# A change to a kernel

A Trainium2 kernel in Tile for eight cores. Each change is traced through the code before it is run; then its result is given, and at the end why.

## The reference

~~~python
import numpy as np
import jax
import jax.numpy as jnp
def _softmax(x, axis=-1):
    return jax.nn.softmax(x, axis=axis)
def _gelu(x):
    return jax.nn.gelu(x, approximate=True)
def _silu(x):
    return jax.nn.silu(x)
def _sigmoid(x):
    return jax.nn.sigmoid(x)
def _layernorm(x, axis=-1, eps=1e-05):
    m = jnp.mean(x, axis=axis, keepdims=True)
    v = jnp.var(x, axis=axis, keepdims=True)
    return (x - m) / jnp.sqrt(v + eps)
def _scatter_add(tgt, idx, src, axis=0):
    return tgt.at[idx].add(src)
def _segment_sum(src, seg, n):
    return jax.ops.segment_sum(src, seg, n)
kernel_name = 'mk_xattn_seq_d1_seqx_r8_24beea'
def setup_float32(seed: int=0):
    np.random.seed(seed)
    _w = jnp.asarray
    def _rec_inputs():
        import jax
        import jax.numpy as jnp
        _rk = jax.random.key(0)
        x = -0.000719 + 1.001 * jax.random.normal(jax.random.fold_in(_rk, 1), (4, 256, 160), jnp.float32)
        _lenS = 256 - jax.random.randint(jax.random.fold_in(_rk, 7), (4,), 0, max(1, 256 // 4) + 1, jnp.int32)
        _lenS2 = 1601 - jax.random.randint(jax.random.fold_in(_rk, 8), (4,), 0, max(1, 1601 // 4) + 1, jnp.int32)
        _ctx_2048P = jax.random.normal(jax.random.fold_in(_rk, 11), (4, 16, 256), jnp.float32)
        _ctx_2048c = jax.random.dirichlet(jax.random.fold_in(_rk, 511), 0.3 * jnp.ones((16,), jnp.float32), (4, 1601))
        _ctx_2048t = jnp.einsum('bsk,bkd->bsd', _ctx_2048c, _ctx_2048P)
        _ctx_2048t = _ctx_2048t * jax.lax.rsqrt(jnp.mean(jnp.square(_ctx_2048t)) + 1e-12) * 0.953939
        ctx_2048 = 0.00257118 + 0.99863 * (_ctx_2048t + 0.3 * jax.random.normal(jax.random.fold_in(_rk, 611), (4, 1601, 256), jnp.float32))
        fside_S_0 = jax.random.uniform(jax.random.fold_in(_rk, 12), (256,), jnp.float32, 0.0, 0.999706)
        return (x, ctx_2048, fside_S_0)
    x, ctx_2048, fside_S_0 = _rec_inputs()
    def _L0_xattn_setup():
        import jax, jax.numpy as jnp
        import numpy as np
        HEADS = 20
        NUM_TOKENS = 4
        IP_SCALE = 1.0
        SEM_SCALE = 0.5
        RESCALE = 1.0
        EPS = 1e-12
        def _l2norm(x, axis=-1):
            n = jnp.sqrt(jnp.sum(x * x, axis=axis, keepdims=True))
            return x / jnp.maximum(n, EPS)
        key = jax.random.key(0)
        ks = jax.random.split(key, 10)
        B, S, C = (2, 128, 160)
        T, E = (81, 256)
        inp = {'hidden_states': jax.random.normal(ks[0], (B, S, C), jnp.float32), 'encoder_hidden_states': jax.random.normal(ks[1], (B, T, E), jnp.float32), 'spatial_mask': jax.random.uniform(ks[2], (S,), jnp.float32), 'W_q': jax.random.normal(ks[3], (C, C), jnp.float32) * C ** (-0.5), 'W_k': jax.random.normal(ks[4], (E, C), jnp.float32) * E ** (-0.5), 'W_v': jax.random.normal(ks[5], (E, C), jnp.float32) * E ** (-0.5), 'W_k_ip': jax.random.normal(ks[6], (E, C), jnp.float32) * E ** (-0.5), 'W_v_ip': jax.random.normal(ks[7], (E, C), jnp.float32) * E ** (-0.5), 'W_out': jax.random.normal(ks[8], (C, C), jnp.float32) * C ** (-0.5), 'b_out': jnp.zeros((C,), jnp.float32)}
        return inp
    _L0_xattn_all = _L0_xattn_setup()
    _L0_xattn_in = {k: v for k, v in _L0_xattn_all.items() if k in ('W_q', 'W_k', 'W_v', 'W_k_ip', 'W_v_ip', 'W_out', 'b_out')}
    del _L0_xattn_all
    return {'x': x, 'ctx_2048': ctx_2048, 'fside_S_0': fside_S_0, 'L0_xattn_W_q': _L0_xattn_in['W_q'], 'L0_xattn_W_k': _L0_xattn_in['W_k'], 'L0_xattn_W_v': _L0_xattn_in['W_v'], 'L0_xattn_W_k_ip': _L0_xattn_in['W_k_ip'], 'L0_xattn_W_v_ip': _L0_xattn_in['W_v_ip'], 'L0_xattn_W_out': _L0_xattn_in['W_out'], 'L0_xattn_b_out': _L0_xattn_in['b_out']}
def reference_float32(x, ctx_2048, fside_S_0, L0_xattn_W_q, L0_xattn_W_k, L0_xattn_W_v, L0_xattn_W_k_ip, L0_xattn_W_v_ip, L0_xattn_W_out, L0_xattn_b_out):
    import jax
    import jax.numpy as jnp
    def _L0_xattn_ref(hidden_states, encoder_hidden_states, spatial_mask, W_q, W_k, W_v, W_k_ip, W_v_ip, W_out, b_out):
        import jax, jax.numpy as jnp
        import numpy as np
        HEADS = 20
        NUM_TOKENS = 4
        IP_SCALE = 1.0
        SEM_SCALE = 0.5
        RESCALE = 1.0
        EPS = 1e-12
        def _l2norm(x, axis=-1):
            n = jnp.sqrt(jnp.sum(x * x, axis=axis, keepdims=True))
            return x / jnp.maximum(n, EPS)
        B, S, C = hidden_states.shape
        H = HEADS
        Dh = C // H
        attn_scale = Dh ** (-0.5)
        residual = hidden_states
        text_ehs = encoder_hidden_states[:, :-NUM_TOKENS]
        ip_ehs = encoder_hidden_states[:, -NUM_TOKENS:]
        def heads(x):
            return x.reshape(B, -1, H, Dh).transpose(0, 2, 1, 3)
        q = heads(hidden_states @ W_q)
        k_t = heads(text_ehs @ W_k)
        v_t = heads(text_ehs @ W_v)
        scores_t = jnp.einsum('bhsd,bhtd->bhst', q, k_t) * attn_scale
        probs_t = jax.nn.softmax(scores_t, axis=-1)
        text_out = jnp.einsum('bhst,bhtd->bhsd', probs_t, v_t)
        text_out = text_out.transpose(0, 2, 1, 3).reshape(B, S, C)
        k_ip = heads(ip_ehs @ W_k_ip)
        v_ip = heads(ip_ehs @ W_v_ip)
        attn_scores = jnp.einsum('bhsd,bhnd->bhsn', q, k_ip) * attn_scale
        qsem = jnp.einsum('bhst,bte->bhse', probs_t, text_ehs)
        qsem = _l2norm(qsem)
        ip_n = _l2norm(ip_ehs)
        sem = jnp.einsum('bhse,bne->bhsn', qsem, ip_n)
        sem = jax.lax.stop_gradient(sem)
        fused = attn_scores + SEM_SCALE * sem
        probs_ip = jax.nn.softmax(fused, axis=-1)
        probs_ip = probs_ip * spatial_mask[None, None, :, None]
        ip_out = jnp.einsum('bhsn,bhnd->bhsd', probs_ip, v_ip)
        ip_out = ip_out.transpose(0, 2, 1, 3).reshape(B, S, C)
        out = text_out + IP_SCALE * ip_out
        out = out @ W_out + b_out
        out = out + residual
        return out / RESCALE
    x = _L0_xattn_ref(x, ctx_2048, fside_S_0, L0_xattn_W_q, L0_xattn_W_k, L0_xattn_W_v, L0_xattn_W_k_ip, L0_xattn_W_v_ip, L0_xattn_W_out, L0_xattn_b_out)
    return x
_drawn_inputs = setup_float32
def setup_float32(seed=0):
    import zlib
    import numpy as np
    out = dict(_drawn_inputs(seed))
    spreads = {'L0_xattn_b_out': (0.0, 0.1)}
    factors = {}
    for name, (base, spread) in spreads.items():
        noise = np.random.default_rng([zlib.crc32(name.encode()), seed]).standard_normal(out[name].shape)
        drawn = base * np.exp(spread * noise) if base else spread * noise
        out[name] = jnp.asarray(drawn.astype(out[name].dtype))
    for name, factor in factors.items():
        out[name] = (out[name] * factor).astype(out[name].dtype)
    return out
def setup_inputs():
    return {k: jnp.asarray(v).astype(jnp.bfloat16) for k, v in setup_float32(0).items()}
def reference(**inputs):
    out = reference_float32(**{k: v.astype(jnp.float32) for k, v in inputs.items()})
    return jax.tree.map(lambda v: v.astype(jnp.bfloat16), out)
~~~

## The kernel

This version passes the check below. Parts that the changes do not touch are left out, as marked.

~~~python
import numpy as np
import concourse.bass as bass
import concourse.tile as tile
from concourse import mybir
from concourse.libnrt import PhysicalAddress, get_dma_mask_from_physical, logical_to_physical_core_id
BF = mybir.dt.bfloat16
F32 = mybir.dt.float32
AF = mybir.ActivationFunctionType
OP = mybir.AluOpType
AX = mybir.AxisListType
NG, NJ = 5, 3
NQ = 3
W = 280
UW = 269
SCALE = 8.0 ** -0.5
LN_SCALE = float(2.0 ** 20)
PRE = "fffff a f a a f a f a f a 2 aaa 2 a 2 a 2 3 a 2 aaa 3 3"
POST = ("2 3 3", "3 2", "2 3 3")
LIMIT = 60.0
def input_shard_spec():
    b = ("core_a", "core_b")
    return {"x": (b, None, None), "ctx_2048": (b, None, None),
            "L0_xattn_W_q": (None, "hbm"), "L0_xattn_W_k": (None, "hbm"), "L0_xattn_W_v": (None, "hbm"),
            "L0_xattn_W_k_ip": (None, "hbm"), "L0_xattn_W_v_ip": (None, "hbm"), "L0_xattn_W_out": ("hbm", None)}
def kernel(tc, ins, outs):
    nc = tc.nc
    out = outs[0]
    x, ctx, fs = ins["x"], ins["ctx_2048"], ins["fside_S_0"]
    wq, wk, wv = ins["L0_xattn_W_q"], ins["L0_xattn_W_k"], ins["L0_xattn_W_v"]
    wki, wvi = ins["L0_xattn_W_k_ip"], ins["L0_xattn_W_v_ip"]
    wo, bo = ins["L0_xattn_W_out"], ins["L0_xattn_b_out"]
    from contextlib import ExitStack
    with ExitStack() as es:
        sb = es.enter_context(tc.tile_pool(name="sb", bufs=1))
        wk_pool = es.enter_context(tc.tile_pool(name="wkp", bufs=2))
        ps = es.enter_context(tc.tile_pool(name="ps", bufs=1, space=bass.MemoryType.PSUM))
        vcopy, acopy, pcopy = nc.vector.tensor_copy, nc.scalar.copy, nc.gpsimd.tensor_copy
        def bank(shape, dt=F32, name="bk", tag="ub"):
            return ps.tile(shape, dt, name=name, tag=tag, bufs=2)
        EC = [sb.tile([128, 12, W], BF, name=f"EC{c}") for c in range(2)]
        main = ctx[0, 0:1536, :].rearrange("(p c) e -> p c e", c=12)
        eye = sb.tile([128, 128], BF, name="eye")
        m16 = sb.tile([128, 4, 4], F32, name="m16")
        maskt = sb.tile([128, 4], F32, name="maskt")
        MK = sb.tile([128, 4, 128], BF, name="MK")
        xt = sb.tile([128, 2, 160], BF, name="xt")
        WQ = sb.tile([80, 176], BF, name="WQ")
        WK = sb.tile([128, 176], BF, name="WK")
        WVI = sb.tile([128, 2, 84], BF, name="WVI")
        WKI = sb.tile([128, 176], BF, name="WKI")
        WVP = sb.tile([128, 2, 80], BF, name="WVP")
        WOT = sb.tile([80, 160], BF, name="WOT")
        WW = sb.tile([121, 160], BF, name="WW")
        m80 = sb.tile([80, 10], F32, name="m80")
        eyeh = sb.tile([128, 128], BF, name="eyeh")
        fsb = sb.tile([128, 2], BF, name="fsb")
        tl = sb.tile([65, 256], BF, name="tl")
        ET5 = sb.tile([128, 5, W], BF, name="ET5")
        warm = sb.tile([128, 512], BF, name="warm")
        ones = sb.tile([128, 128], BF, name="ones")
        ET_ = mybir.EngineType
# ... lines 62 to 64 left out
        nc.vector.memset(warm[:], 0.0)
        nc.vector.memset(eye[:], 1.0)
        nc.vector.memset(m16[:], 1.0)
        nc.gpsimd.affine_select(eye[:], eye[:], [[-1, 128]], OP.is_equal, 0.0, base=0, channel_multiplier=1)
        nc.gpsimd.affine_select(m16[:], m16[:], [[-8, 4], [-32, 4]], OP.is_ge, 0.0, base=0, channel_multiplier=1)
        nc.gpsimd.affine_select(m16[:], m16[:], [[8, 4], [32, 4]], OP.is_ge, 0.0, base=7, channel_multiplier=-1)
        nc.vector.tensor_reduce(maskt[:], m16[:], AX.X, OP.add)
        vcopy(MK[:], maskt[:].unsqueeze(2).to_broadcast([128, 4, 128]))
        nc.sync.dma_start(out=xt[:], in_=x[0, :, :].rearrange("(i b k) c -> k i b c", b=2, k=2))
        nc.scalar.dma_start(out=EC[0][:, 0:4, 8:264], in_=main[:, 0:4, :])
        nc.gpsimd.dma_start(out=tl[:], in_=ctx[0, 1536:1601, :])
# ... lines 76 to 80 left out
        for j in range(2):
            nc.sync.dma_start(out=ET5[64 * j:64 * j + 64, :, 8:264],
                              in_=ctx[0, 1536:1600, :].unsqueeze(1).to_broadcast([64, 5, 256]))
        nc.sync.dma_start(out=EC[1][:, :, 8:264], in_=main[:, :, :])
        for k in range(2):
            nc.sync.dma_start(out=fsb[64 * k:64 * k + 64], in_=fs[:].rearrange("(i b k) -> k i b", b=2, k=2)[k])
        nc.sync.dma_start(out=WW[120:121, :], in_=bo[:].rearrange("(a c) -> a c", a=1))
        nc.sync.dma_start(out=WKI[:, 0:160], in_=wki[:, :].rearrange("(p a) c -> p (a c)", a=2))
        nc.sync.dma_start(out=WVP[:], in_=wvi[:, :].rearrange("(p a) c -> p a c", a=2))
        nc.sync.dma_start(out=WOT[:], in_=wo[:, :])
        nc.sync.dma_start(out=WW[40:120, :], in_=wo[:, :])
        nc.vector.memset(WQ[:, 160:176], 0.0)
        nc.vector.memset(WK[:, 160:176], 0.0)
# ... lines 94 to 98 left out
        nc.gpsimd.memset(m80[:], 1.0)
        nc.gpsimd.affine_select(m80[:], m80[:], [[-8, 10]], OP.is_ge, 0.0, base=0, channel_multiplier=1)
        nc.gpsimd.affine_select(m80[:], m80[:], [[8, 10]], OP.is_ge, 0.0, base=7, channel_multiplier=-1)
        nc.gpsimd.tensor_scalar(eyeh[:], eye[:], 0.5, None, OP.mult)
        lnb = sb.tile([128, 2], F32, name="lnb")
        nc.gpsimd.memset(lnb[:, 0:1], 1e-30)
        nc.gpsimd.memset(lnb[:, 1:2], float(0.5 * np.log(LN_SCALE)))
        def rsqrt(ap):
            nc.scalar.activation(ap, ap, AF.Ln, scale=LN_SCALE, bias=lnb[:, 0:1])
            nc.scalar.activation(ap, ap, AF.Exp, scale=-0.5, bias=lnb[:, 1:2])
        wps = bank([128, 512], F32, "wps", "ua")
        def warmup(k, n):
            for _ in range(k):
                nc.tensor.matmul(wps[:, 0:n], warm[:, 0:128], warm[:, 0:n], start=True, stop=True)
        xT = sb.tile([80, 2, 256], BF, name="xT")
        QR = sb.tile([128, NQ, 256], BF, name="QR")
        QB = [sb.tile([128, 4, 128], BF, name=f"QB_{g}") for g in range(NG)]
        ETs = [sb.tile([128, 2, 4, 128], BF, name=f"ET_{s}") for s in range(NJ)]
        KG = sb.tile([128, NQ, NJ, 128], BF, name="KG")
        VT = sb.tile([128, 12, 84], BF, name="VT")
        def qquads(lo, hi, q_ps, copy=vcopy):
            for q in range(lo, hi):
                for a in range(2):
                    for r in range(4):
                        nc.tensor.matmul(q_ps[32 * r:32 * r + 32, q - lo, :], WQ[:, 80 * a + 32 * q:80 * a + 32 * q + 32],
                                         xT[:, a, :], start=(a == 0), stop=(a == 1), tile_position=(0, 32 * r),
                                         skip_group_check=True)
            return lambda: copy(QR[:, lo:hi, :], q_ps)
        def qmask(g):
            q, m = g // 2, 2 * (g % 2)
            for j in range(2):
                nc.vector.tensor_scalar(QB[g][:].rearrange("p (b j) s -> p b j s", b=2)[:, :, j],
                                        QR[:, q, :].rearrange("p (b s) -> p b s", b=2), maskt[:, m + j:m + j + 1], None, OP.mult)
        def transposes(s, tps, engs, halves=(0, 1)):
            for eh in halves:
                for c in range(4):
                    nc.tensor.transpose(tps[eh][:, c, :], EC[0][:, 4 * s + c, 8:264].rearrange("p (e a) -> p a e", a=2)[:, eh, :], eye[:])
            for eh in halves:
                if engs[eh]:
                    engs[eh](ETs[s][:, eh], tps[eh])
        def kproj(s, q0, q1, copy, tag):
            kp = bank([128, q1 - q0, 128], F32, "kp", tag)
            for q in range(q0, q1):
                for eh in range(2):
                    for r in range(4):
                        nc.tensor.matmul(kp[32 * r:32 * r + 32, q - q0, :], WK[:, 80 * eh + 32 * q:80 * eh + 32 * q + 32],
                                         ETs[s][:, eh, r, :], start=(eh == 0), stop=(eh == 1),
                                         tile_position=(0, 32 * r), skip_group_check=True)
            return lambda: copy(KG[:, q0:q1, s, :], kp[:])
        def slots(e, c0, c1):
            ap = EC[e][:, c0:c1, :]
            return bass.AP(tensor=ap.tensor, offset=ap.offset, ap=[ap.ap[0], [W, c1 - c0], [UW, 2], [1, 8]])
        def vproj(c0, tag):
            vp = bank([128, 2, 84], F32, "vp", tag)
            for i in range(2):
                c = c0 + i
                for eh in range(2):
                    nc.tensor.matmul(vp[:, i, :], ETs[c // 4][:, eh, c % 4, :], WVI[:, eh, :],
                                     start=(eh == 0), stop=(eh == 1))
            def evac():
                vcopy(VT[:, c0:c0 + 2, :], vp[:])
                fill_v(0, c0, c0 + 2)
                fill_ip(0, c0, c0 + 2)
            return evac
        def fill_v(g, c0=0, c1=12):
            pcopy(slots(g % 2, c0, c1), VT[:, c0:c1, 16 * g:16 * g + 16].rearrange("p c (k d) -> p c k d", k=2))
        def fill_ip(c, c0=0, c1=12):
            pcopy(EC[c][:, c0:c1, 265:269], VT[:, c0:c1, 80:84])
        PT, PTT, UB = {}, {}, {}
        def scores(g, s):
            sc = ps.tile([128, 4, 512], F32, name="sc", tag="sc", bufs=1)
            for r in range(4):
                nc.tensor.matmul(sc[:, r, :], KG[32 * r:32 * r + 32, g // 2, s, :],
                                 QB[g][32 * r:32 * r + 32].rearrange("p h s -> p (h s)"),
                                 start=True, stop=True, tile_position=(32 * r, 0))
            pt = wk_pool.tile([128, 4, 4, 128], BF, name="pt", tag="pt", bufs=7)
            nc.scalar.activation(pt[:].rearrange("p r h s -> p r (h s)"), sc[:], AF.Exp, scale=SCALE)
            PT[g, s] = pt
        def ubank(g, j):
            if (g, j) in UB:
                return UB[g, j], False
            UB[g, j] = bank([128, 512], F32, f"ub{j}", "ua" if j < 2 else "ub")
            return UB[g, j], True
        def umain(g, s, heads, stop=False):
            for j in heads:
                ub, first = ubank(g, j)
                e = EC[g % 2]
                o = 0 if j % 2 == 0 else 8
                for c in range(4):
                    nc.tensor.matmul(ub[:, 0:UW], PT[g, s][:, c, j, :], e[:, 4 * s + c, o:o + UW],
                                     start=(first and c == 0), stop=(stop and c == 3))
        def utail(g, heads, stops=()):
            first = {u: ubank(g, u)[1] for u in heads}
            for u in heads:
                j, bk = u % 2, u // 2
                nc.tensor.matmul(UB[g, u][:, 0:UW], PTT["t"][64 * j:64 * j + 61, g, 128 * bk:128 * bk + 128],
                                 ET5[64 * j:64 * j + 61, g, 8 * j:8 * j + UW],
                                 start=first[u], stop=u in stops, tile_position=(64 * j, 0))
# ... lines 197 to 210 left out
        ETT = sb.tile([128, 2, 65], BF, name="ETT")
# ... lines 212 to 231 left out
        def tails():
            sc = ps.tile([128, 4, 512], F32, name="sc", tag="sc", bufs=1)
            for g in range(NG):
                r, m = g % 4, 2 * (g % 2)
                nc.tensor.matmul(sc[:, r, 256 * (g // 4):256 * (g // 4) + 256],
                                 KTB[32 * r:32 * r + 32, g // 2, m:m + 2].rearrange("p j t -> p (j t)"),
                                 QR[32 * r:32 * r + 32, g // 2, :],
                                 start=True, stop=True, tile_position=(32 * r, 0))
            ptt = sb.tile([128, NG, 256], BF, name="ptt")
            nc.scalar.activation(ptt[:, 0:4], sc[:, :, 0:256], AF.Exp, scale=SCALE)
            nc.scalar.activation(ptt[:, 4], sc[:, 0, 256:512], AF.Exp, scale=SCALE)
            PTT["t"] = ptt
        KTS = sb.tile([128, NQ, 64], BF, name="KTS")
        KTB = sb.tile([128, NQ, 4, 64], BF, name="KTB")
        VTT = sb.tile([128, 80], BF, name="VTT")
# ... lines 247 to 275 left out
        KB = sb.tile([32, NQ, 4, 4], BF, name="KB")
        VB = sb.tile([80, 10, 4], BF, name="VB")
        SIP = sb.tile([128, 2, 12, 4], F32, name="SIP")
        Y = sb.tile([128, 2, 121], BF, name="Y")
        ipn = sb.tile([128, 4], F32, name="ipn")
        ipm = sb.tile([128, 4], F32, name="ipm")
        SIN = sb.tile([128, 2, 2, 4], F32, name="SIN")
        sq = sb.tile([128, 2, 4], BF, name="sq")
        nc.gpsimd.memset(Y[:, :, 120:121], 0.5)
        nc.gpsimd.tensor_tensor(sq[:], ETT[:, :, 61:65], ETT[:, :, 61:65], OP.mult)
        fsf = sb.tile([128, 2], F32, name="fsf")
# ... lines 287 to 307 left out
        def ip_setup2():
            (b,) = ipb
            sip = b[:, 64:160]
            for bk in range(2):
                for q in range(NQ):
                    nc.tensor.matmul(sip[:, 48 * bk + 16 * q:48 * bk + 16 * q + 16], QR[0:32, q, 128 * bk:128 * bk + 128],
                                     KB[:, q].rearrange("p j n -> p (j n)"), start=True, stop=True, skip_group_check=True)
            nc.vector.tensor_scalar(SIP[:].rearrange("p b h n -> p (b h n)"), sip, SCALE, None, OP.mult)
        def vo_setup():
            b = bank([128, 512], F32, "vo")
            nc.tensor.matmul(b[0:40, 0:160], VB[:].rearrange("p h n -> p (h n)"), WOT[:], start=True, stop=True)
            vcopy(WW[0:40, :], b[0:40, 0:160])
        kmx = sb.tile([128, NQ], F32, name="kmx")
        ktm = sb.tile([128, NQ], F32, name="ktm")
        qmx = sb.tile([128, NQ], F32, name="qmx")
        zz = sb.tile([128, NQ, 16], BF, name="zz")
        flag = sb.tile([1, 1], mybir.dt.int32, name="flag")
        def kbound(q):
            nc.vector.tensor_reduce(kmx[:, q:q + 1], KG[:, q].rearrange("p s t -> p (s t)"), AX.X, OP.max,
                                    apply_absolute_value=True)
        def qbound():
            nc.vector.tensor_reduce(ktm[:], KTS[:], AX.X, OP.max, apply_absolute_value=True)
            nc.vector.tensor_reduce(qmx[:], QR[:], AX.X, OP.max, apply_absolute_value=True)
        def bound():
            nc.vector.tensor_tensor(kmx[:], kmx[:], ktm[:], OP.max)
            nc.vector.tensor_tensor(kmx[:], kmx[:], qmx[:], OP.mult)
            nc.vector.tensor_tensor(zz[:], kmx[:].unsqueeze(2).to_broadcast([128, NQ, 16]),
                                    m16[:].rearrange("p j r -> p (j r)").unsqueeze(1).to_broadcast([128, NQ, 16]), OP.mult)
        def bound2():
            bd = bank([1, 40], F32, "bd", "ub")
            nc.tensor.matmul(bd[:], ones[:, 0:1], zz[:].rearrange("p q n -> p (q n)")[:, 0:40], start=True, stop=True)
            bm = sb.tile([1, 1], F32, name="bm")
            nc.vector.tensor_reduce(bm[:], bd[:], AX.X, OP.max)
            nc.vector.tensor_scalar(flag[:], bm[:], 4.0 * LIMIT / SCALE, None, OP.is_gt)
        US = {}
        def ucopy(g, pr):
            if pr == 0:
                US[g] = wk_pool.tile([128, 2, 1064], F32, name="us", tag="us", bufs=2)
            for j in (2 * pr, 2 * pr + 1):
                b = (j % 2) * UW
                vcopy(US[g][:, pr, b:b + UW], UB[g, j][:, 0:UW])
        def phase(*gens):
            gens = list(gens)
            while gens:
                for z in list(gens):
                    if next(z, 1):
                        gens.remove(z)
        def finalize(g, split=False):
# ... lines 356 to 360 left out
            rz = wk_pool.tile([128, 2, 2], F32, name="rz", tag="rz")
            nsq = wk_pool.tile([128, 2, 2], F32, name="nsq", tag="nsq")
            f = wk_pool.tile([128, 2, 2], F32, name="f", tag="f")
            fu = wk_pool.tile([128, 4, 4], F32, name="fu", tag="fu")
            mx = wk_pool.tile([128, 4], F32, name="mx", tag="mx")
            zi = wk_pool.tile([128, 4], F32, name="zi", tag="zi")
            f4 = fu[:].rearrange("p (a b) n -> p a b n", a=2)
            z4 = zi[:].rearrange("p (a b) -> p a b", a=2)
            if not split:
                nc.vector.reciprocal(rz[:], zv)
                yield 0
            for u in range(4):
                a, b = u // 2, u % 2
                if split and b == 0:
                    nc.vector.reciprocal(rz[:, a], zv[:, a])
                    yield 0
                junk = wk_pool.tile([128, 256], BF, name="junk", tag="junk", bufs=4)
                e0 = 8 if b == 0 else UW
                ev = us[:, a, e0:e0 + 256]
                if split and u == 2:
                    nc.scalar.activation(junk[:], ev, AF.Square, scale=rz[:, a, b:b + 1], accum_out=f[:, a, b:b + 1])
                else:
                    nc.vector.scalar_tensor_tensor(junk[:], ev, rz[:, a, b:b + 1], ev, OP.mult, OP.mult,
                                                   accum_out=nsq[:, a, b:b + 1])
                    yield int(split and u == 1)
            for lo, hi in ((0, 2), (3, 4)) if split else ((0, 4),):
                fl, nl, rl = (t[:].rearrange("p a b -> p (a b)")[:, lo:hi] for t in (f, nsq, rz))
                nc.vector.tensor_tensor(fl, nl, rl, OP.mult)
                yield 0
            nc.vector.tensor_tensor(Y[:, :, 40 + 16 * g:56 + 16 * g].rearrange("p a (b d) -> p a b d", b=2), vv,
                                    rz[:].unsqueeze(3).to_broadcast([128, 2, 2, 8]), OP.mult)
            yield 0
            nc.vector.tensor_tensor(f4, ipv, ipn[:].unsqueeze(1).unsqueeze(1).to_broadcast([128, 2, 2, 4]), OP.mult)
            yield 1
            rsqrt(f[:])
            nc.vector.scalar_tensor_tensor(f[:], f[:], 1e12, rz[:], OP.min, OP.mult)
            yield 0
            nc.vector.tensor_tensor(f4, f4, f[:].unsqueeze(3).to_broadcast([128, 2, 2, 4]), OP.mult)
            yield 0
            nc.vector.tensor_tensor(f4, f4, SIP[:, :, 2 * g:2 * g + 2], OP.add)
            yield 0
            nc.vector.tensor_reduce(mx[:], fu[:], AX.X, OP.max)
            yield 0
            nc.vector.tensor_tensor(fu[:], fu[:], mx[:].unsqueeze(2).to_broadcast([128, 4, 4]), OP.subtract)
            if split:
                nc.scalar.activation(fu[:], fu[:], AF.Exp)
            yield 1
            if not split:
                nc.scalar.activation(fu[:], fu[:], AF.Exp)
            nc.vector.tensor_reduce(zi[:], fu[:], AX.X, OP.add)
            yield 0
            nc.vector.reciprocal(zi[:], zi[:])
            yield 0
            nc.vector.tensor_tensor(z4, z4, fsf[:].unsqueeze(2).to_broadcast([128, 2, 2]), OP.mult)
            yield 0
            nc.vector.tensor_tensor(Y[:, :, 8 * g:8 * g + 8].rearrange("p a (b n) -> p a b n", b=2), f4,
                                    z4.unsqueeze(3).to_broadcast([128, 2, 2, 4]), OP.mult)
            yield 1
        def small():
            return [wk_pool.tile([128, n], F32, name=nm, tag=nm, bufs=5) for nm, n in (("st", 8), ("wl", 4), ("ful", 4))]
        def finalize_last(g, u, tiles):
            st, w, fu = tiles
            bk, h = u // 2, 2 * g + u % 2
            nsq, rz, nm, zi = (st[:, i:i + 1] for i in range(4))
            ub = UB[g, u]
            e0, zc, vc = (8, 264, 0) if u % 2 == 0 else (0, 256, 261)
            vs = ub[:, vc:vc + 8]
            junk = wk_pool.tile([128, 256], BF, name="junkl", tag="junkl", bufs=2)
            nc.vector.reciprocal(rz, ub[:, zc:zc + 1])
            nc.scalar.activation(junk[:], ub[:, e0:e0 + 256], AF.Square, scale=rz, accum_out=nsq)
            rsqrt(nsq)
            yield 0
            nc.vector.scalar_tensor_tensor(w[:], ub[:, zc + 1:zc + 5], rz, ipm[:], OP.mult, OP.mult)
            yield 0
            nc.vector.tensor_scalar(Y[:, bk, 40 + 8 * h:48 + 8 * h], vs, rz, None, OP.mult)
            yield 1
            nc.vector.scalar_tensor_tensor(w[:], nsq.to_broadcast([128, 4]), 1e12, w[:], OP.min, OP.mult)
            yield 0
            yield 0
            nc.vector.tensor_tensor_reduce(fu[:], w[:], SIN[:, bk, u % 2, :], 1.0, 3e38, OP.add, OP.min, nm)
            nc.scalar.activation(fu[:], fu[:], AF.Exp, scale=-1.0, bias=nm, accum_out=zi)
            yield 1
            nc.vector.reciprocal(zi, zi)
            yield 0
            nc.vector.tensor_scalar(Y[:, bk, 4 * h:4 * h + 4], fu[:], zi, fsf[:, bk:bk + 1], OP.mult, OP.mult)
            yield 1
        def finalize_pair(g):
            rz, nsq, f, mx = (wk_pool.tile([128, 2], F32, name=nm, tag=nm) for nm in ("prz", "pnq", "pf", "pmx"))
            fu = wk_pool.tile([128, 2, 4], F32, name="pfu", tag="pfu")
            for u, (e0, zc) in enumerate(((8, 264), (0, 256))):
                junk = wk_pool.tile([128, 256], BF, name="junkl", tag="junkl", bufs=2)
                nc.vector.reciprocal(rz[:, u:u + 1], UB[g, u][:, zc:zc + 1])
                nc.scalar.activation(junk[:], UB[g, u][:, e0:e0 + 256], AF.Square, scale=rz[:, u:u + 1],
                                     accum_out=nsq[:, u:u + 1])
                if u:
                    rsqrt(nsq[:])
                yield 0
            for u, zc in enumerate((264, 256)):
                nc.vector.scalar_tensor_tensor(fu[:, u], UB[g, u][:, zc + 1:zc + 5], rz[:, u:u + 1], ipn[:], OP.mult, OP.mult)
                yield 0
            for u, vc in enumerate((0, 261)):
                h = 2 * g + u
                nc.vector.tensor_scalar(Y[:, 0, 40 + 8 * h:48 + 8 * h], UB[g, u][:, vc:vc + 8], rz[:, u:u + 1], None, OP.mult)
                yield 0
            b24 = [128, 2, 4]
            nc.vector.tensor_scalar(f[:], nsq[:], 1e12, None, OP.min)
            yield 0
            nc.vector.tensor_tensor(fu[:], fu[:], f[:].unsqueeze(2).to_broadcast(b24), OP.mult)
            yield 0
            nc.vector.tensor_tensor(fu[:], fu[:], SIP[:, 0, 2 * g:2 * g + 2], OP.add)
            yield 0
            nc.vector.tensor_reduce(mx[:], fu[:], AX.X, OP.max)
            yield 0
            nc.vector.tensor_tensor(fu[:], fu[:], mx[:].unsqueeze(2).to_broadcast(b24), OP.subtract)
            nc.scalar.activation(fu[:], fu[:], AF.Exp)
            yield 0
            nc.vector.tensor_reduce(mx[:], fu[:], AX.X, OP.add)
            yield 0
            nc.vector.reciprocal(mx[:], mx[:])
            yield 0
            nc.vector.tensor_scalar(mx[:], mx[:], fsf[:, 0:1], None, OP.mult)
            yield 0
            nc.vector.tensor_tensor(Y[:, 0, 8 * g:8 * g + 8].rearrange("p (b n) -> p b n", b=2), fu[:],
                                    mx[:].unsqueeze(2).to_broadcast(b24), OP.mult)
            yield 1
        A, B = (0, 1), (2, 3)
        every = [sb.tile([128, 2, 2, 320], BF, name=f"every{b}") for b in range(2)]
        total = [sb.tile([128, 2, 320], BF, name=f"total{b}") for b in range(2)]
        mine = [sb.tile([64, 2, 160], BF, name=f"mine{b}") for b in range(2)]
        umain(0, 0, B)
        scores(1, 0)
        utail(0, A, A)
        ucopy(0, 0)
        kbound(0)
        kbound(1)
        umain(0, 1, B)
        umain(0, 2, (2,))
# ... lines 498 to 503 left out
        place = {1: {"0A1": (1, 2), "0B1": (2, 0), "2A0": (2, 1)},
                 2: {"0A0": (2, 2), "0B0": (3, 0), "1B1": (3, 1), "2B1": (3, 2)},
                 3: {"1A1": (4, 0), "1B0": (4, 1), "2B0": (4, 2)}}
        fz = None
        for g in range(1, NG - 1):
            def block(j, units, stop=False):
                for u in units:
                    umain(g, j, (u,), stop)
                    at = place[g].get(f"{j}{'AABB'[u]}{u % 2}")
                    if at:
                        scores(*at)
# ... lines 515 to 520 left out
            if g == 1:
                rsqrt(ipn[:])
            if g > 1:
                phase(fz)
# ... lines 525 to 535 left out
            if g == 2:
                nc.gpsimd.tensor_scalar(ipm[:], ipn[:], -1.0, None, OP.mult)
                nc.gpsimd.tensor_scalar(SIN[:], SIP[:, :, 8:10], -1.0, None, OP.mult)
                for e in every:
                    nc.gpsimd.memset(e[:], 0.0)
# ... lines 541 to 544 left out
            block(1, B)
            block(2, A, True)
            ucopy(g, 0)
            if g == NG - 2:
                new = finalize(g, True)
                phase(fz, new)
            block(2, B, True)
            ucopy(g, 1)
            if g + 2 < NG:
# ... lines 554 to 559 left out
        umain(g, 1, A)
        utail(g, A + B)
        umain(g, 2, A, True)
        for s in range(NJ):
            umain(g, s, (2,), s == 2)
        for s in range(NJ):
            umain(g, s, (3,), s == 2)
        gens = dict(f=fz, a=finalize_pair(g), **{str(u): finalize_last(g, u, tiles[u]) for u in (2, 3)})
        def steps(seq):
            for ch in seq.replace(" ", ""):
                next(gens[ch])
        phase(fz, old)
        steps(PRE)
        big = nc.values_load(flag[0:1, 0:1], min_val=0, max_val=1)
        with tc.If(big > 0, preferred_fallthrough_block=True):
            KGF = sb.tile([128, 20, 448], BF, name="KGF")
            QBF = sb.tile([128, 20, 128], BF, name="QBF")
            VTF = sb.tile([128, 13, 2, 80], BF, name="VTF")
            qi = sb.tile([128, 128], BF, name="qi")
            ki = sb.tile([128, 448], BF, name="ki")
            P = sb.tile([128, 4, 384], BF, name="P")
            Pt = sb.tile([128, 64], BF, name="Pt")
            PF = sb.tile([128, 13, 128], BF, name="PF")
            rzf = sb.tile([128, 20], F32, name="rzf")
            nf = sb.tile([128, 20], F32, name="nf")
            mf = sb.tile([128, 20], F32, name="mf")
            wf = sb.tile([128, 20, 4], F32, name="wf")
            vf = sb.tile([128, 20, 8], F32, name="vf")
            kf = KGF[:].rearrange("p (b h) t -> p b h t", b=2)
            for q in range(NQ):
                n = min(4, 10 - 4 * q)
                for out_, in_ in ((kf[:, :, 4 * q:4 * q + n, 0:384], KG[:, q].rearrange("p s t -> p (s t)")),
                                  (kf[:, :, 4 * q:4 * q + n, 384:448], KTS[:, q, :])):
                    vcopy(out_, in_.unsqueeze(1).unsqueeze(1).to_broadcast([128, 2, n, in_.shape[-1]]))
            for g in range(NG):
                vcopy(QBF[:].rearrange("p (b h) t -> p b h t", b=2)[:, :, 2 * g:2 * g + 2],
                      QB[g][:].rearrange("p (b j) t -> p b j t", b=2))
            vcopy(VTF[:, 0:12], VT[:, :, 0:80].unsqueeze(2).to_broadcast([128, 12, 2, 80]))
            vcopy(VTF[:, 12], VTT[:].unsqueeze(1).to_broadcast([128, 2, 80]))
            nc.vector.memset(Pt[:], 0.0)
            with tc.For_i(0, 20, 1) as i:
# ... lines 601 to 604 left out
                sc = ps.tile([128, 4, 512], F32, name="scf", tag="sc", bufs=1)
                for r in range(4):
                    nc.tensor.matmul(sc[:, r, 0:445], qi[32 * r:32 * r + 32], ki[32 * r:32 * r + 32, 0:445],
                                     start=True, stop=True, tile_position=(32 * r, 0))
                nm = wk_pool.tile([128, 1], F32, name="nmf", tag="nmf")
                nc.vector.tensor_reduce(nm[:], sc[:, :, 0:445], AX.XY, OP.max, negate=True)
                nc.vector.tensor_scalar(nm[:], nm[:], SCALE, None, OP.mult)
                nc.scalar.activation(P[:], sc[:, :, 0:384], AF.Exp, scale=SCALE, bias=nm[:])
                nc.scalar.activation(Pt[:, 0:61], sc[:, 0, 384:445], AF.Exp, scale=SCALE, bias=nm[:])
                pp = ps.tile([128, 4, 1024], BF, name="pp", tag="sc", bufs=1)
                for c in range(12):
                    nc.tensor.transpose(pp[:, c // 4, 128 * (c % 4):128 * (c % 4) + 128],
                                        P[:, c % 4, 128 * (c // 4):128 * (c // 4) + 128], eye[:])
                nc.tensor.transpose(pp[0:64, 3, 0:128], Pt[:], eye[:])
                acopy(PF[:, 0:12, :].rearrange("p (b c) s -> p b (c s)", b=3), pp[:, 0:3, 0:512])
                acopy(PF[0:64, 12, :], pp[0:64, 3, 0:128])
                ue = bank([128, 512], F32, "ue", "ua")
                for c in range(13):
                    n = 128 if c < 12 else 61
                    nc.tensor.matmul(ue[:, 0:UW], PF[0:n, c, :], EC[0][:, c, 0:UW] if c < 12 else ET5[0:n, 0, 0:UW],
                                     start=(c == 0), stop=(c == 12))
                rz = wk_pool.tile([128, 1], F32, name="rzi", tag="rzi")
                nq = wk_pool.tile([128, 1], F32, name="nqi", tag="nqi")
                junk = wk_pool.tile([128, 256], BF, name="junkl", tag="junkl", bufs=2)
                nc.vector.reciprocal(rz[:], ue[:, 264:265])
                nc.scalar.activation(junk[:], ue[:, 8:264], AF.Square, scale=rz[:], accum_out=nq[:])
                vcopy(rzf[:, bass.ds(i, 1)], rz[:])
                vcopy(nf[:, bass.ds(i, 1)], nq[:])
                nc.vector.scalar_tensor_tensor(wf[:].rearrange("p i n -> p (i n)")[:, bass.ds(i * 4, 4)], ue[:, 265:269],
                                               rz[:], ipn[:], OP.mult, OP.mult)
                nc.vector.tensor_scalar(vf[:].rearrange("p i d -> p (i d)")[:, bass.ds(i * 8, 8)], ue[:, 0:8],
                                        rz[:], None, OP.mult)
            rsqrt(nf[:])
            nc.vector.tensor_scalar(nf[:], nf[:], 1e12, None, OP.min)
            vcopy(tiles[3][0][:, 0:1], nf[:, 19:20])
            nc.vector.tensor_scalar(tiles[3][1][:], wf[:, 19], -1.0, None, OP.mult)
            b20 = [128, 20, 4]
            nc.vector.tensor_tensor(wf[:], wf[:], nf[:].unsqueeze(2).to_broadcast(b20), OP.mult)
            nc.vector.tensor_scalar(tiles[2][1][:], wf[:, 18], -1.0, None, OP.mult)
            nc.vector.tensor_tensor(wf[:].rearrange("p (b h) n -> p b h n", b=2), wf[:].rearrange("p (b h) n -> p b h n", b=2),
                                    SIP[:, :, 0:10], OP.add)
            nc.vector.tensor_reduce(mf[:], wf[:], AX.X, OP.max)
            nc.vector.tensor_tensor(wf[:], wf[:], mf[:].unsqueeze(2).to_broadcast(b20), OP.subtract)
            nc.scalar.activation(wf[:], wf[:], AF.Exp)
            nc.vector.tensor_reduce(mf[:], wf[:], AX.X, OP.add)
            nc.vector.reciprocal(mf[:], mf[:])
            for bk in range(2):
                h = slice(10 * bk, 10 * bk + 10)
                nc.vector.tensor_scalar(mf[:, h], mf[:, h], fsf[:, bk:bk + 1], None, OP.mult)
                nc.vector.tensor_tensor(Y[:, bk, 0:40].rearrange("p (h n) -> p h n", n=4), wf[:, h],
                                        mf[:, h].unsqueeze(2).to_broadcast([128, 10, 4]), OP.mult)
                vcopy(Y[:, bk, 40:120].rearrange("p (h d) -> p h d", d=8), vf[:, h])
        yT = sb.tile([121, 2, 128], BF, name="yT")
        fin = ps.tile([128, 4, 512], F32, name="fin", tag="sc", bufs=1)
        yT_ps = [fin[0:121, 3, 0:64].bitcast(BF), bank([121, 128], BF, "yt", "ua")[:]]
        o_ps = [[fin[0:64, 1 + k, 0:160] for k in range(2)], [bank([64, 160], F32, "o10", "ua")[:], fin[0:64, 0, 0:160]]]
        def base(bk):
            for k in range(2):
                nc.tensor.matmul(o_ps[bk][k], eyeh[:, 64 * k:64 * k + 64], xt[:, bk, :], start=True, stop=False)
        def project(bk):
            for k in range(2):
                nc.tensor.matmul(o_ps[bk][k], yT[:, bk, 64 * k:64 * k + 64], WW[:], start=False, stop=True)
        base(0)
        base(1)
        steps(POST[0])
        nc.tensor.transpose(yT_ps[0], Y[:, 0, :], eye[:])
        steps(POST[1])
        vcopy(yT[:, 0, :], yT_ps[0])
        project(0)
        steps(POST[2])
        nc.tensor.transpose(yT_ps[1], Y[:, 1, :], eye[:])
        vcopy(yT[:, 1, :], yT_ps[1])
        for k in range(2):
            acopy(mine[0][:, k, :], o_ps[0][k])
        project(1)
        for k in range(2):
            (vcopy, acopy)[k](mine[1][:, k, :], o_ps[1][k])
        with tc.collective(replica_groups=[list(range(8))], shared_outs=[e[:] for e in every], sems=2) as cc:
            for bk in range(2):
                for arm in tc.SwitchCoreId([ET_.Pool]):
                    def core(r):
                        return logical_to_physical_core_id(arm.logical - arm.logical % 8 + r, arm.node_id_4, trn_type="TRN2")
                    rank, root = arm.logical % 8, core(0)
                    pa = PhysicalAddress.from_phys(root, node_id=arm.node_id_4)
                    p0 = 64 * (rank // 2 % 2)
                    cc.remote_dma(every[bk][p0:p0 + 64, rank // 4, rank % 2, :], mine[bk][:].rearrange("p k o -> p (k o)"),
                                  remote_sem=cc.sems[bk], pid=pa.pnc, routing_id=pa.rid,
                                  dma_engine_mask=get_dma_mask_from_physical(arm.pa.phys, root))
                    if rank == 0:
                        cc.wait_inc(cc.sems[bk], sum(bin(get_dma_mask_from_physical(core(r), root)).count("1")
                                                     for r in range(8)), acquire=[every[bk][:]])
        for bk in range(2):
            for hb in range(2):
                nc.vector.tensor_tensor(total[bk][:, hb, :], every[bk][:, hb, 0, :], every[bk][:, hb, 1, :], OP.add)
                (nc.sync, nc.scalar)[hb].dma_start(
                    out=out[2 * hb:2 * hb + 2, :, :].rearrange("b (i t k) o -> t (b i) (k o)", t=2, k=2)[bk],
                    in_=total[bk][:, hb, :])
        order.close()
~~~

## The check

Each version is built for the chip and then run in the instruction-level simulator with its race detector on. The run must end, and the outputs must be finite and agree with the reference within bounds. A version can fail by a data race, a semaphore race, a deadlock, NaN or inf, wrong values, a read of memory that it has not written, or a refusal by the build. The simulator fills memory that was never written with NaN and refuses most reads of bytes that still belong to an earlier tile. Tile gives a tile its slot at its first write; tiles of one tag take their slots in the order in which the code first writes them, while other ready work may be reordered; a deadlock over slots is found when the kernel is built.

## Change 1, to the kernel above

~~~diff
--- before.py
+++ after.py
@@ -14,8 +14,8 @@
 UW = 269
 SCALE = 8.0 ** -0.5
 LN_SCALE = float(2.0 ** 20)
-PRE = "fffff a f a a f a f a f a 2 aaa 2 a 2 a 2 3 a 2 aaa 3 3"
-POST = ("2 3 3", "3 2", "2 3 3")
+PRE = ("fffff a f aa f a f a f a 2 aaaa 2 2 3 aaa 2", "2 33")
+POST = ("2 3 3 3", "2 2 3 3")
 LIMIT = 60.0
 def input_shard_spec():
     b = ("core_a", "core_b")
@@ -445,7 +445,8 @@
             nc.vector.tensor_scalar(Y[:, bk, 4 * h:4 * h + 4], fu[:], zi, fsf[:, bk:bk + 1], OP.mult, OP.mult)
             yield 1
         def finalize_pair(g):
-            rz, nsq, f, mx = (wk_pool.tile([128, 2], F32, name=nm, tag=nm) for nm in ("prz", "pnq", "pf", "pmx"))
+            rz, nsq, nm, zi = (wk_pool.tile([128, 2], F32, name=nm, tag=nm) for nm in ("prz", "pnq", "pnm", "pzi"))
+            w = wk_pool.tile([128, 2, 4], F32, name="pw", tag="pw")
             fu = wk_pool.tile([128, 2, 4], F32, name="pfu", tag="pfu")
             for u, (e0, zc) in enumerate(((8, 264), (0, 256))):
                 junk = wk_pool.tile([128, 256], BF, name="junkl", tag="junkl", bufs=2)
@@ -456,33 +457,25 @@
                     rsqrt(nsq[:])
                 yield 0
             for u, zc in enumerate((264, 256)):
-                nc.vector.scalar_tensor_tensor(fu[:, u], UB[g, u][:, zc + 1:zc + 5], rz[:, u:u + 1], ipn[:], OP.mult, OP.mult)
+                nc.vector.scalar_tensor_tensor(w[:, u], UB[g, u][:, zc + 1:zc + 5], rz[:, u:u + 1], ipm[:], OP.mult, OP.mult)
                 yield 0
             for u, vc in enumerate((0, 261)):
                 h = 2 * g + u
                 nc.vector.tensor_scalar(Y[:, 0, 40 + 8 * h:48 + 8 * h], UB[g, u][:, vc:vc + 8], rz[:, u:u + 1], None, OP.mult)
                 yield 0
-            b24 = [128, 2, 4]
-            nc.vector.tensor_scalar(f[:], nsq[:], 1e12, None, OP.min)
-            yield 0
-            nc.vector.tensor_tensor(fu[:], fu[:], f[:].unsqueeze(2).to_broadcast(b24), OP.mult)
-            yield 0
-            nc.vector.tensor_tensor(fu[:], fu[:], SIP[:, 0, 2 * g:2 * g + 2], OP.add)
-            yield 0
-            nc.vector.tensor_reduce(mx[:], fu[:], AX.X, OP.max)
-            yield 0
-            nc.vector.tensor_tensor(fu[:], fu[:], mx[:].unsqueeze(2).to_broadcast(b24), OP.subtract)
-            nc.scalar.activation(fu[:], fu[:], AF.Exp)
-            yield 0
-            nc.vector.tensor_reduce(mx[:], fu[:], AX.X, OP.add)
-            yield 0
-            nc.vector.reciprocal(mx[:], mx[:])
-            yield 0
-            nc.vector.tensor_scalar(mx[:], mx[:], fsf[:, 0:1], None, OP.mult)
-            yield 0
-            nc.vector.tensor_tensor(Y[:, 0, 8 * g:8 * g + 8].rearrange("p (b n) -> p b n", b=2), fu[:],
-                                    mx[:].unsqueeze(2).to_broadcast(b24), OP.mult)
-            yield 1
+            for u in range(2):
+                nc.vector.scalar_tensor_tensor(w[:, u], nsq[:, u:u + 1].to_broadcast([128, 4]), 1e12, w[:, u], OP.min, OP.mult)
+                yield 0
+            for u in range(2):
+                nc.vector.tensor_tensor_reduce(fu[:, u], w[:, u], SIN[:, 0, u, :], 1.0, 3e38, OP.add, OP.min, nm[:, u:u + 1])
+                nc.scalar.activation(fu[:, u], fu[:, u], AF.Exp, scale=-1.0, bias=nm[:, u:u + 1], accum_out=zi[:, u:u + 1])
+                yield 0
+            nc.vector.reciprocal(zi[:], zi[:])
+            yield 0
+            for u in range(2):
+                h = 2 * g + u
+                nc.vector.tensor_scalar(Y[:, 0, 4 * h:4 * h + 4], fu[:, u], zi[:, u:u + 1], fsf[:, 0:1], OP.mult, OP.mult)
+                yield 0
         A, B = (0, 1), (2, 3)
         every = [sb.tile([128, 2, 2, 320], BF, name=f"every{b}") for b in range(2)]
         total = [sb.tile([128, 2, 320], BF, name=f"total{b}") for b in range(2)]
@@ -569,7 +562,18 @@
             for ch in seq.replace(" ", ""):
                 next(gens[ch])
         phase(fz, old)
-        steps(PRE)
+        steps(PRE[0])
+        yT = sb.tile([121, 2, 128], BF, name="yT")
+        yT0 = bank([121, 128], BF, "yt0", "ua")
+        o0 = bank([64, 2, 160], F32, "o0", "ua")
+        def block0():
+            nc.tensor.transpose(yT0[:], Y[:, 0, :], eye[:])
+            acopy(yT[:, 0, :], yT0[:])
+            for k in range(2):
+                nc.tensor.matmul(o0[:, k, :], eyeh[:, 64 * k:64 * k + 64], xt[:, 0, :], start=True, stop=False)
+                nc.tensor.matmul(o0[:, k, :], yT[:, 0, 64 * k:64 * k + 64], WW[:], start=False, stop=True)
+        steps(PRE[1])
+        block0()
         big = nc.values_load(flag[0:1, 0:1], min_val=0, max_val=1)
         with tc.If(big > 0, preferred_fallthrough_block=True):
             KGF = sb.tile([128, 20, 448], BF, name="KGF")
@@ -618,7 +622,7 @@
                 nc.tensor.transpose(pp[0:64, 3, 0:128], Pt[:], eye[:])
                 acopy(PF[:, 0:12, :].rearrange("p (b c) s -> p b (c s)", b=3), pp[:, 0:3, 0:512])
                 acopy(PF[0:64, 12, :], pp[0:64, 3, 0:128])
-                ue = bank([128, 512], F32, "ue", "ua")
+                ue = bank([128, 512], F32, "ue", "ub")
                 for c in range(13):
                     n = 128 if c < 12 else 61
                     nc.tensor.matmul(ue[:, 0:UW], PF[0:n, c, :], EC[0][:, c, 0:UW] if c < 12 else ET5[0:n, 0, 0:UW],
@@ -654,31 +658,21 @@
                 nc.vector.tensor_tensor(Y[:, bk, 0:40].rearrange("p (h n) -> p h n", n=4), wf[:, h],
                                         mf[:, h].unsqueeze(2).to_broadcast([128, 10, 4]), OP.mult)
                 vcopy(Y[:, bk, 40:120].rearrange("p (h d) -> p h d", d=8), vf[:, h])
-        yT = sb.tile([121, 2, 128], BF, name="yT")
+            block0()
         fin = ps.tile([128, 4, 512], F32, name="fin", tag="sc", bufs=1)
-        yT_ps = [fin[0:121, 3, 0:64].bitcast(BF), bank([121, 128], BF, "yt", "ua")[:]]
-        o_ps = [[fin[0:64, 1 + k, 0:160] for k in range(2)], [bank([64, 160], F32, "o10", "ua")[:], fin[0:64, 0, 0:160]]]
-        def base(bk):
-            for k in range(2):
-                nc.tensor.matmul(o_ps[bk][k], eyeh[:, 64 * k:64 * k + 64], xt[:, bk, :], start=True, stop=False)
-        def project(bk):
-            for k in range(2):
-                nc.tensor.matmul(o_ps[bk][k], yT[:, bk, 64 * k:64 * k + 64], WW[:], start=False, stop=True)
-        base(0)
-        base(1)
+        yT1 = bank([121, 128], BF, "yt1", "ub")
+        o1 = [fin[0:64, k, 0:160] for k in range(2)]
+        for k in range(2):
+            nc.tensor.matmul(o1[k], eyeh[:, 64 * k:64 * k + 64], xt[:, 1, :], start=True, stop=False)
         steps(POST[0])
-        nc.tensor.transpose(yT_ps[0], Y[:, 0, :], eye[:])
+        acopy(mine[0][:], o0[:])
         steps(POST[1])
-        vcopy(yT[:, 0, :], yT_ps[0])
-        project(0)
-        steps(POST[2])
-        nc.tensor.transpose(yT_ps[1], Y[:, 1, :], eye[:])
-        vcopy(yT[:, 1, :], yT_ps[1])
+        nc.tensor.transpose(yT1[:], Y[:, 1, :], eye[:])
+        vcopy(yT[:, 1, :], yT1[:])
         for k in range(2):
-            acopy(mine[0][:, k, :], o_ps[0][k])
-        project(1)
+            nc.tensor.matmul(o1[k], yT[:, 1, 64 * k:64 * k + 64], WW[:], start=False, stop=True)
         for k in range(2):
-            (vcopy, acopy)[k](mine[1][:, k, :], o_ps[1][k])
+            (vcopy, acopy)[k](mine[1][:, k, :], o1[k])
         with tc.collective(replica_groups=[list(range(8))], shared_outs=[e[:] for e in every], sems=2) as cc:
             for bk in range(2):
                 for arm in tc.SwitchCoreId([ET_.Pool]):
~~~

### Trace

1. The diff in order.
   - `PRE` becomes a pair of strings and `POST` goes from three strings to two.
   - `finalize_pair` gets new tiles (tags `pnm`, `pzi`, `pw`) and drops `pf` and `pmx`. Its tail now works per head with `ipm` and `SIN`.
   - After `steps(PRE[0])` come `yT`, `yT0` and `o0` (both banks of tag `ua`) and `block0()`.
   - `ue` in the fallback moves from `ua` to `ub`, and the fallback ends with `block0()`.
   - After the `If`, `fin` (tag `sc`) holds `o1` in its banks 0 and 1, and `yT1` takes tag `ub`. `mine[0]` is one copy from `o0`.

2. Does every generator get exactly the steps it has?
   - `finalize_pair` yields 2 (square), 2 (`w`), 2 (`Y` values), 2 (`nsq` product), 2 (reduce and exp), 1 (reciprocal) and 2 (`Y` probabilities), which is 13. The `a` marks in `PRE[0]` are 1+2+1+1+1+4+3 = 13. The last one runs the `u = 1` write of `Y[:, 0, 36:40]`, and no StopIteration follows.
   - `finalize_last` has 8 yields. Unit 2 gets 4 in `PRE[0]`, 1 in `PRE[1]`, then 1 and 2, which is 8. Unit 3 gets 1, 2, 3 and 2, which is also 8.
   - The `f` marks are 5+4 = 9, as before.

3. Is `Y[:, 0, :]` complete when `block0` transposes it?
   - In `finalize(3, True)` the `rsqrt` part has 5 yields and the last part 4. Together these are the 9 `f` steps left after `phase(fz, old)` has run the middle part. Part of `finalize`, and the line that rotates `fz` and `old`, are left out. The count fits `fz` being the split generator, and the final `yield 1` follows its `Y` write.
   - Heads 8 and 9 of block 0 come only from `finalize_pair(4)`: value columns 104:120 and probability columns 32:40. Units 2 and 3 have `bk = u // 2 = 1` and never touch block 0. Column 120 was set to 0.5.
   - All block 0 writers therefore precede the transpose in program order, and their tiles carry the dependencies.

4. The arithmetic of the new pair.
   - `w = -(U·ipn)·rz`, because `ipm` is `ipn` times -1.0. It is multiplied by `min(nsq, 1e12)` after `rsqrt(nsq[:])`, which runs at `u = 1` over both columns.
   - `tensor_tensor_reduce(fu[:, u], w[:, u], SIN[:, 0, u, :], ..., OP.add, OP.min, nm[:, u:u + 1])` gives minus the fused score, and `nm` is its minimum, which is minus the maximum. Exp with scale -1.0 and bias `nm` gives exp(fused - max), and `zi` takes the sum.
   - `SIN[:]` is written for both blocks from `SIP[:, :, 8:10]`, so `SIN[:, 0, 0]` is head 8 and `SIN[:, 0, 1]` is head 9. Both `ipm` and `SIN` are written at `g == 2`.
   - Shapes are [128,4] against [128,4] with [128,1] scalars in fp32. Each Vector instruction takes at most one tensor from PSUM, `UB[4, u]`. The name `nm` inside the generator expression has its own scope.
   - The result equals the removed max-subtract form.

5. Tag `ua`, two banks. Before `block0` they hold `UB[4,0]` and `UB[4,1]`. The next first writes in code order are `yT0` (the transpose) and `o0` (the first base matmul). Could either wait for a reader that comes later? The last reads of `UB[4,0]` and `UB[4,1]` are the value scalings at `a` steps 5 and 6, long before. `tile()` is called before `PRE[1]`, but no slot is taken until the first write. Both banks are then held across the `If`, so `ue` could not go there, and its tag did change.

6. Tag `ub`. `UB[4,2]` and `UB[4,3]` fill it. `ue` inside the `If` needs one of them released. `finalize_last` reads `ub` in its steps 1, 2 and 3 only. Unit 2 is at step 5 and unit 3 at step 3 when the `If` begins, so both are finished with it. The loop body has one `ue` per trip, whose readers are in the same trip. `yT1` comes after the `If`. Tag `sc` has `scf` and `pp` in the fallback and then `fin`, whose first write is after the `If`. The banks total 2+2+4 = 8.

7. State handed to the fallback. It overwrites `tiles[3][0][:, 0:1]` and `tiles[3][1]` as unit 3 should stand after step 3, and `tiles[2][1]` with `nf` multiplied in, as after step 5. The counts are 5 and 3, which match. Block 0 of `Y` is rewritten in full there, so the earlier `o0` would be stale. The second `block0()` repeats the transpose, rewrites `yT[:, 0, :]` and restarts both groups with `start=True`, so nothing is added twice.

8. Accumulation bits in `o0`. Both halves, 640 bytes each, share one bank and quadrants 0 and 1. The Trainium skill (PSUM page) says a starting matmul clears the bits of the whole bank over its quadrants.
   - At `k = 0`, the base starts and the projection adds with stop. Only then does `k = 1` start, and clearing the bits of a finished half leaves its data.
   - Could the `k = 1` base be hoisted ahead of the `k = 0` projection, which waits on the ACT copy of `yT`? That order would lose the residual of half 0. The two write the same bank of one tensor, and such TensorE pairs keep queue order. The skill's TensorE page states that MATMULs start and complete in program order. The question closes on that queue order, though it is the tightest place in the change.

9. `o1`. Bases for `k = 0` and `k = 1` sit in banks 0 and 1 of `fin`, so the second start clears nothing of the first. The projections add later. `yT1` is in a `ub` bank, so its transpose, which clears bits, does not reach them. The final reads are VectorE on bank 0 and ScalarE on bank 1, so they do not collide. `project` and `base` have no remaining callers.

10. Operand and reader checks.
    - `yT0` is [121,128] bf16, the transpose of [128,121]. ScalarE may read bf16 from PSUM.
    - The projection takes [121,64] against `WW` [121,160] and gives [64,160]. `WW` rows 0:40 come from `vo_setup`, whose call is in a line left out. Rows 40:120 and row 120 come from DMAs issued at the start.
    - `acopy(mine[0][:], o0[:])` is [64,2,160] on both sides and reads after the last project. It also follows the `If`, so it sees whichever `block0` ran last. `mine[0]` is written before the collective reads it.
    - SBUF growth is a few dozen bytes per partition.

11. Weighing. No step leaves a fault. The riskiest new access is the second `start=True` into the `o0` bank beside a half that waits for `yT`. It is closed by the interleaved order of the loop in `block0` and TensorE's in-order matmuls. A smaller risk is the use of PSUM tiles on both sides of the `If`, and the slot accounts of steps 5 and 6 cover it. The forecast is that the version passes.

Verdict before the run: it passes the check (chance of passing: 85 in 100).

### Result

The version passed the check.

## Why change 1 passed

A near version produced NaN or inf:

~~~text
concourse.bass_interp.WorkerFailure: Worker process crashed during simulation: 1 (exit code 1), 2 (exit code 1), 3 (exit code 1), 4 (exit code 1), 5 (exit code 1), 6 (exit code 1), 7 (exit code 1), 8 (exit code 1)
Worker 1 raised bass_rust.NonfiniteError: yt1_1239 has 512 nan elements, 3.3057851239669422%
(The other workers' errors are in this exception's `raised`, and on stderr.)
~~~

From that version to this one:

~~~diff
--- before.py
+++ after.py
@@ -16,5 +16,5 @@
 LN_SCALE = float(2.0 ** 20)
 PRE = ("fffff a f aa f a f a f a 2 aaaa 2 2 3 aaa 2", "2 33")
-POST = ("2 3 3", "2 2 3 3")
+POST = ("2 3 3 3", "2 2 3 3")
 LIMIT = 60.0
 def input_shard_spec():
@@ -569,11 +569,8 @@
         def block0():
             nc.tensor.transpose(yT0[:], Y[:, 0, :], eye[:])
-            for k in range(2):
-                nc.tensor.matmul(o0[:, k, :], eyeh[:, 64 * k:64 * k + 64], xt[:, 0, :], start=True, stop=False,
-                                 skip_group_check=True)
             acopy(yT[:, 0, :], yT0[:])
             for k in range(2):
-                nc.tensor.matmul(o0[:, k, :], yT[:, 0, 64 * k:64 * k + 64], WW[:], start=False, stop=True,
-                                 skip_group_check=True)
+                nc.tensor.matmul(o0[:, k, :], eyeh[:, 64 * k:64 * k + 64], xt[:, 0, :], start=True, stop=False)
+                nc.tensor.matmul(o0[:, k, :], yT[:, 0, 64 * k:64 * k + 64], WW[:], start=False, stop=True)
         steps(PRE[1])
         block0()
~~~

The result turns on two places.

First, the step strings must exhaust every generator. `finalize_last` yields 8 times, and its write of `Y[:, bk, 4 * h:4 * h + 4]` stands before the eighth. Unit 3 gets 1 step in `PRE[0]`, 2 in `PRE[1]`, then 3 and 2 from `POST = ("2 3 3 3", "2 2 3 3")`: 8. The near version's `"2 3 3"` gives 7. Head 9's probabilities, `Y[:, 1, 36:40]`, were then unwritten when `yt1` was transposed: 4 rows × 128 = 512 of 15488 elements, the message's 3.3058%. The simulator's NaN fill comes from the checker's rules; the count comes from the code.

Second, `o0` holds two halves in one bank. The Trainium skill's PSUM page states that a starting matmul clears the written bits of its whole bank over its quadrants. The passing loop finishes half 0 before half 1 starts. The near version started both bases first, so projection 0 would have overwritten base 0 and lost part of the residual: finite and wrong, by the skill's rule. The NaN stopped that run first, so this effect was not run alone.

On a chip. No chip run of this version is shown, and a pass in the simulator leaves that open.

The trace in hindsight. The forecast was right. Steps 2 and 8 decided it: step 2's counts (13, 8, 8 and 9) recount correctly, and step 8 names the bit clearing that the interleaved loop avoids. Step 3 rested partly on left-out lines for which generator `fz` is, and step 10 on the unprinted call of `vo_setup`. The pass settles both for this run, and step 8's doubt about hoisting the second base. Whether the fallback of steps 6 and 7 was executed is not shown.

To carry over. When generators are advanced by hand-written strings, count each generator's marks over all strings against its yields up to and including the one after its last write. When two accumulation groups share a PSUM bank and quadrants, check that the second start comes after the first group's last matmul.
